# A change to a kernel

A Trainium2 kernel in Tile for eight cores. Each change is traced through the code before it is run; then its result is given, and at the end why.

## The inputs

From the reference program:

~~~python
kernel_name = 'mk_seq_preln_d2_jaxref_r8_228978'
~~~

The reference program's inputs, by name, type and shape, before any split over the cores:

~~~text
L0_attn_x: bfloat16 [8, 512, 128]
L0_attn_Wq: bfloat16 [128, 128]
L0_attn_Wk: bfloat16 [128, 128]
L0_attn_Wv: bfloat16 [128, 128]
L0_attn_Wbeta: bfloat16 [128, 4]
L0_attn_Wo: bfloat16 [128, 128]
L0_attn_g_norm: bfloat16 [32]
L0_ffn_ln1_g: bfloat16 [128]
L0_ffn_ln1_b: bfloat16 [128]
L0_ffn_ln2_g: bfloat16 [128]
L0_ffn_ln2_b: bfloat16 [128]
L0_ffn_wq: bfloat16 [128, 128]
L0_ffn_bq: bfloat16 [128]
L0_ffn_wk: bfloat16 [128, 128]
L0_ffn_bk: bfloat16 [128]
L0_ffn_wv: bfloat16 [128, 128]
L0_ffn_bv: bfloat16 [128]
L0_ffn_wo: bfloat16 [128, 128]
L0_ffn_bo: bfloat16 [128]
L0_ffn_gate_w: bfloat16 [128, 8]
L0_ffn_gate_b: bfloat16 [8]
L0_ffn_w1: bfloat16 [8, 128, 512]
L0_ffn_b1: bfloat16 [8, 512]
L0_ffn_w2: bfloat16 [8, 512, 128]
L0_ffn_b2: bfloat16 [8, 128]
L1_attn_w_qkv: bfloat16 [128, 3072]
L1_attn_w_out: bfloat16 [1024, 128]
L1_attn_b_out: bfloat16 [128]
L1_attn_ln_gamma: bfloat16 [128]
L1_attn_ln_beta: bfloat16 [128]
L1_ffn_w_freq_real: bfloat16 [128, 128]
L1_ffn_w_freq_imag: bfloat16 [128, 128]
L1_ffn_bias: bfloat16 [128]
~~~

## The kernel

This version passes the check below. Parts that the changes do not touch are left out, as marked.

~~~python
import math
import numpy as np
import ml_dtypes
import concourse.tile as tile
import concourse.bass as bass
from concourse import mybir
from concourse.kernels.custom_comms.mesh import tile_mesh_allgather_device
BF = mybir.dt.bfloat16
F32 = mybir.dt.float32
AF = mybir.ActivationFunctionType
OP = mybir.AluOpType
AX = mybir.AxisListType
BIG = -1.0e30
L0_SHIFT = 70.0
L0_LIMIT = 150.0
L1_LIMIT = 76.0
L0_THR = (L0_LIMIT * math.sqrt(8.0)) ** 2
L1_THR = (L1_LIMIT * math.sqrt(32.0) / 128.0) ** 4
def input_shard_spec():
    return {"L0_attn_x": (("core_a", "core_b", "hbm"), None, None)}
def _consts():
    i = np.arange(128)
    cols = {}
    parts = []
    def add(name, a):
        a = np.asarray(a, np.float32).reshape(128, -1)
        cols[name] = (sum(p.shape[1] for p in parts), a.shape[1])
        parts.append(a)
# ... lines 29 to 41 left out
    def addf(name, a):
        a = np.asarray(a, np.float32).reshape(128, -1)
        fcols[name] = (sum(p.shape[1] for p in fparts), a.shape[1])
        fparts.append(a)
# ... lines 46 to 56 left out
def kernel(tc, ins, outs):
    nc = tc.nc
    out = outs[0]
    V, S, G, T, Y = nc.vector, nc.scalar, nc.gpsimd, nc.tensor, nc.sync
# ... lines 61 to 64 left out
    with tc.sbuf_pool(name="w", bufs=1) as wp, tc.sbuf_pool(name="wk", bufs=2) as wk, tc.psum_pool(name="ps", bufs=1) as pp:
        x0 = wp.tile([128, 4, 128], BF, name="x0")
        Y.dma_start(x0[:], ins["L0_attn_x"][0].rearrange("(t p) f -> p t f", p=128))
        wA = wp.tile([128, 388], BF, name="wA")
# ... lines 69 to 72 left out
        cb = wp.tile([128, cbf.shape[1]], BF, name="cb")
        Y.dma_start(cb[:], cbf_d[:, :])
        epst = {}
        for e in (1e-5, 1e-6, 1e-10):
            epst[e] = wp.tile([128, 1], F32, name="eps%d" % len(epst))
            V.memset(epst[e][:], e)
        identt = wp.tile([128, 128], BF, name="identt")
# ... lines 80 to 82 left out
        cfs = wp.tile([128, cf.shape[1]], F32, name="cfs")
        C = lambda n: cb[:, ccol[n][0]:ccol[n][0] + ccol[n][1]]
        CF = lambda n: cfs[:, fcol[n][0]:fcol[n][0] + fcol[n][1]]
        def load(name, shape, src, dt=BF, eng=None):
            t = wp.tile(shape, dt, name=name)
            (eng or Y).dma_start(t[:], src)
            return t
        vecs = ["L0_ffn_ln1_g", "L0_ffn_ln1_b", "L0_ffn_ln2_g", "L0_ffn_ln2_b", "L0_ffn_bq", "L0_ffn_bv"]
        vt = wp.tile([128, 8], BF, name="vt")
        vtf = wp.tile([128, 8], F32, name="vtf")
# ... lines 93 to 102 left out
        rows = wp.tile([128, 4, 128], BF, name="rows")
# ... lines 104 to 108 left out
        WoG = wp.tile([128, 128], BF, name="WoG")
# ... lines 110 to 113 left out
        w1 = load("w1", [128, 8, 512], ins["L0_ffn_w1"].rearrange("e h f -> h e f"))
        w2 = load("w2", [128, 8, 4, 128], ins["L0_ffn_w2"].rearrange("e (c p) h -> p e c h", p=128))
        b1r = load("b1r", [32, 128], ins["L0_ffn_b1"].rearrange("e (c f) -> (e c) f", f=128))
        b2r = wp.tile([40, 128], BF, name="b2r")
# ... lines 118 to 122 left out
        def rep(name, key):
            t = wp.tile([128, 128], BF, name=name)
            Y.dma_start(t[:], ins[key].rearrange("(o f) -> o f", o=1).to_broadcast([128, 128]))
            return t
# ... lines 127 to 130 left out
        def bank(dt=F32, n=512, tag=None):
            bankno[0] += 1
            return pp.tile([128, n], dt, name="bk", tag=tag or ("m", "pva", "m", "pvb")[bankno[0] % 4], bufs=1 if (tag or ("m", "pva", "m", "pvb")[bankno[0] % 4]) != "m" else 2)
        def pair():
            return pp.tile([128, 2, 512], F32, name="pr", tag="sc", bufs=2)
        def row_attention(n, dh, scale, q_of, k_of, mask, v_of, o_of):
            for h in range(n):
                for q in range(4):
                    qm = wk.tile([128, 128], BF, name="sqm", tag="sqm")
# ... lines 140 to 142 left out
                    mx = wk.tile([128, 4], F32, name="smx", tag="smx")
                    V.tensor_reduce(mx[:, 0:1], ps[:], axis=AX.X, op=OP.max)
                    V.tensor_scalar_mul(mx[:, 1:2], mx[:, 0:1], -scale)
                    P = wk.tile([128, 2, 4, 128], BF, name="P", tag="P", bufs=4)[:, 0].rearrange("p a b -> p (a b)")
# ... lines 147 to 151 left out
                    PT_ = wk.tile([128, 2, 4, 128], BF, name="P", tag="P", bufs=4)[:, 0].rearrange("p a b -> p (a b)")
# ... lines 153 to 157 left out
        def flag_reg(cnt, n, name):
            p = bank(tag="m")
            T.matmul(p[0:1, 0:1], lhsT=cnt, rhs=one[0:n, :], start=True, stop=True)
            f = wp.tile([1, 1], mybir.dt.int32, name=name)
            V.tensor_copy(f[:], p[0:1, 0:1])
            return f
        m16 = wp.tile([128, 16], BF, name="m16")
        G.tensor_copy(m16[:], CF("mask16"))
        one = wp.tile([128, 1], BF, name="one")
        G.memset(one[:], 1.0)
        def stats(src, nm):
            st = wk.tile([128, 4, 6], F32, name="st", tag="st")
            mv = wp.tile([128, 4, 2], F32, name="mv" + nm)
            for t in range(4):
                V.bn_stats(st[:, t, :], src[:, t, :])
            for t in range(4):
                V.bn_aggr(mv[:, t, :], st[:, t, :])
            return mv
        def epsc(e):
            return epst[e][:, 0:1]
        def ln(dst, src, eps, scale=1.0):
            S.activation(dst, src, AF.Ln, bias=epsc(eps), scale=scale)
        def mexp(dst):
            S.activation(dst, dst, AF.Exp, scale=-0.5)
        def rsqrt(dst, src, eps, scale=1.0):
            ln(dst, src, eps, scale)
            mexp(dst)
        mv = stats(x0, "a")
        rs = wp.tile([128, 4], F32, name="rsa")
        rsqrt(rs[:], mv[:, :, 1], 1e-5)
        xh = wp.tile([128, 4, 128], BF, name="xh")
        xT = wp.tile([128, 512], BF, name="xT")
# ... lines 190 to 195 left out
        sq = wp.tile([128, 4, 256], BF, name="sq")
        ss = wp.tile([128, 4, 8], F32, name="ss")
# ... lines 198 to 204 left out
        rn = wp.tile([128, 4, 8], F32, name="rn")
        S.activation(rn[:], ss[:], AF.Ln)
        S.activation(rn[:], rn[:], AF.Exp, scale=-0.5)
        be = wp.tile([128, 4, 4], F32, name="be")
# ... lines 209 to 212 left out
        qk = wp.tile([128, 4, 8, 32], BF, name="qk")
        R = wp.tile([128, 4, 2, 4, 32], BF, name="R")
# ... lines 215 to 220 left out
        qT, kT, kbT = [wp.tile([128, 512], BF, name=n) for n in ("qT", "kT", "kbT")]
# ... lines 222 to 226 left out
        Q1 = wp.tile([128, 8, 4, 512], BF, name="Q1")
# ... lines 228 to 232 left out
        XX = wp.tile([128, 2, 2, 8, 32], BF, name="XX")
        L8 = wp.tile([128, 2, 8, 32], BF, name="L8")
        L32 = wp.tile([128, 2, 8, 32], BF, name="L32")
        bcm = lambda m, n: C(m).unsqueeze(1).to_broadcast([128, n, 128])
        bc8 = lambda m: C(m).unsqueeze(1).to_broadcast([128, 8, 32])
        def gram_blocks(lh, rh, evac):
            for hp in range(2):
                pr = pair()
                for t in range(4):
                    for hh in range(2):
                        h = 2 * hp + hh
                        for b in range(4):
                            cs = slice(t * 128 + 32 * b, t * 128 + 32 * b + 32)
                            T.matmul(pr[32 * b:32 * b + 32, hh, t * 32:(t + 1) * 32], lhsT=lh[32 * h:32 * h + 32, cs], rhs=rh[32 * h:32 * h + 32, cs], start=True, stop=True, tile_position=(32 * h, 32 * b))
                ac = wk.tile([128, 8, 32], BF, name="ac", tag="ac", bufs=4)
                S.copy(ac[:].rearrange("p (h t) j -> p h (t j)", h=2), pr[:, :, 0:128])
                evac(hp, ac[:])
        def ev_a(f, a):
            V.tensor_tensor(L8[:, f], a, bc8("m8"), OP.mult)
            G.tensor_tensor(L32[:, f], a, bc8("m32"), OP.mult)
            V.tensor_tensor(XX[:, f, 0], a, bc8("m1"), OP.mult)
            V.tensor_tensor(XX[:, f, 0], XX[:, f, 0], bc8("id"), OP.add)
        def ev_at(f, a):
            V.tensor_tensor(XX[:, f, 1], a, bc8("m1t"), OP.mult)
            V.tensor_tensor(XX[:, f, 1], XX[:, f, 1], bc8("id"), OP.add)
        def gram(lh, rh, evac):
            for hp in range(2):
                pr = pair()
                for t in range(4):
                    for hh in range(2):
                        h = 2 * hp + hh
                        sl = slice(32 * h, 32 * h + 32)
                        T.matmul(pr[:, hh, t * 128:(t + 1) * 128], lhsT=lh[sl, t * 128:(t + 1) * 128], rhs=rh[sl, t * 128:(t + 1) * 128], start=True, stop=True)
                evac(hp, pr[:].rearrange("p h (t j) -> p (h t) j", j=128))
        def diag(out, lhsT, rhs):
            for q in range(8):
                for b in range(4):
                    sl = slice(32 * b, 32 * b + 32)
                    T.matmul(out[sl, q, :], lhsT=lhsT[sl, q, :], rhs=rhs[sl, q, :], start=True, stop=True, tile_position=(32 * b, 32 * b))
# ... lines 272 to 278 left out
        for L, last in ((L8, False), (L32, True)):
            NT = wk.tile([128, 2, 8, 32], BF, name="NT", tag="NT")
# ... lines 281 to 285 left out
            for it in range(2):
                for f in range(2):
                    p = bank()
                    diag(v32(p, 0), NT[:, f], Yc[f])
                    y = wk.tile([128, 8, 32], BF, name="Yh", tag="Yh", bufs=6)
                    V.tensor_tensor(y[:], XX[:, f, 0], v32(p, 0), OP.subtract)
                    Yc[f] = y[:]
            if not last:
                XN = wk.tile([128, 2, 2, 8, 32], BF, name="XN", tag="XN")
            else:
                gram(kbT, kT, lambda hp, p: S.copy(hv(Af, hp), p))
                X32T = wk.tile([128, 2, 8, 32], BF, name="X32T", tag="X32T")
# ... lines 298 to 305 left out
            if not last:
                XX = XN
        pt = bank(BF)
        T.transpose(pt[:, 0:32], b1r[:], ident[0:32, 0:32])
        b1T = wp.tile([128, 32], F32, name="b1T")
        V.tensor_copy(b1T[:], pt[:, 0:32])
        nb = wp.tile([128, 32], F32, name="nb")
        V.tensor_scalar_mul(nb[:], b1T[:], -1.0)
        nbr = wp.tile([128, 32], F32, name="nbr")
        V.tensor_scalar(nbr[:], nb[:], 0.0, -1.0, OP.max, OP.mult)
        RB = wp.tile([128, 8, 4, 40], BF, name="RB")
        RA = wp.tile([128, 4, 4, 40], BF, name="RA")
        nbo = wp.tile([128, 32], F32, name="nbo")
        V.tensor_scalar(nbo[:], b1T[:], 0.0, -1.0, OP.max, OP.mult)
        RBo = wp.tile([128, 8, 40], BF, name="RBo")
# ... lines 321 to 348 left out
        U0 = wp.tile([128, 4, 4, 32], F32, name="U0")
        W = wp.tile([128, 4, 4, 32], BF, name="W")
        WT = wp.tile([128, 4, 128], BF, name="WT")
        Z = Z0
        for it in range(3):
# ... lines 354 to 376 left out
            Z = Zn
# ... lines 378 to 382 left out
        U = wp.tile([128, 4, 128], BF, name="U")
        Sb = wp.tile([128, 4, 128], BF, name="Sb")
# ... lines 385 to 401 left out
        x1, xl = [wp.tile([128, 4, 128], F32, name=n) for n in ("x1", "xl")]
        hnT = wp.tile([128, 512], BF, name="hnT")
        hsum = wp.tile([128, 4], F32, name="hsum")
        osq, on, oT = [wp.tile([128, 4, 128], d, name=n) for n, d in (("osq", F32), ("on", BF), ("oT", BF))]
        oss, r1, v2 = [wp.tile([128, 4, n], F32, name=m) for m, n in (("oss", 4), ("r1", 1), ("v2", 1))]
        mv = wp.tile([128, 4, 2], F32, name="mvb")
        xh2 = wp.tile([128, 4, 128], BF, name="xh2")
        def chunk(t):
            o = po2[t // 2][:, t % 2, 0:128]
            d = {}
            def a0():
                S.activation(osq[:, t], o, AF.Square)
                V.tensor_reduce(oss[:, t], osq[:, t].rearrange("p (g d) -> p g d", d=32), axis=AX.X, op=OP.add)
            def a1():
                rsqrt(oss[:, t], oss[:, t], 1e-5, scale=1.0 / 32)
                V.tensor_tensor(on[:, t].rearrange("p (h d) -> p h d", d=32), o.rearrange("p (g d) -> p g d", d=32), oss[:, t].unsqueeze(2).to_broadcast([128, 4, 32]), OP.mult)
            def a2():
                pt = bank(BF, tag="m")
                T.transpose(pt[:, 0:128], on[:, t], ident)
                S.copy(oT[:, t], pt[:, 0:128])
            def a3():
                py = bank(tag="pvb")
                T.matmul(py[:, 0:128], lhsT=oT[:, t], rhs=WoG[:], start=True, stop=True)
                V.tensor_tensor(x1[:, t], py[:, 0:128], x0[:, t], OP.add)
            def a4():
                st = wk.tile([128, 6], F32, name="st2", tag="st2")
                V.bn_stats(st[:], x1[:, t])
                V.bn_aggr(mv[:, t], st[:])
            def a5():
                ln(v2[:, t], mv[:, t, 1:2], 1e-10, scale=1.0 + 1e-5)
                mexp(v2[:, t])
                V.tensor_scalar(xh2[:, t], x1[:, t], mv[:, t, 0:1], v2[:, t], OP.subtract, OP.mult)
            def a6():
                pt = bank(BF, tag="pva")
                T.transpose(pt[:, 0:128], xh2[:, t], ident)
                S.activation(hnT[:, t * 128:(t + 1) * 128], pt[:, 0:128], AF.Identity, bias=b1c, scale=g1, accum_out=hsum[:, t:t + 1])
# ... lines 438 to 443 left out
        hbar = wp.tile([128, 4], BF, name="hbar")
# ... lines 445 to 447 left out
        kbar = wp.tile([128, 1], F32, name="kbar")
        V.tensor_reduce(kbar[:], pk[:, 0:4], axis=AX.X, op=OP.add)
        KT = wp.tile([128, 512], BF, name="KT")
        QT = wp.tile([128, 512], BF, name="QT")
# ... lines 452 to 457 left out
        n2 = wp.tile([16, 2], F32, name="n2")
        for i, src in enumerate((QT, KT)):
            sq_ = wk.tile([128, 512], BF, name="qs", tag="qs")
# ... lines 461 to 465 left out
        cntb = wp.tile([16, 1], BF, name="cntb")
# ... lines 467 to 472 left out
        Va = wp.tile([128, 4, 16, 9], BF, name="Va")
# ... lines 474 to 479 left out
        bvp = wp.tile([128, 128], BF, name="bvp")
# ... lines 481 to 483 left out
        cb0 = wp.tile([128, 128], BF, name="cb0")
        V.tensor_tensor(cb0[:], pc[:, 0:128], bo_r, OP.add)
        nsh = wp.tile([128, 1], F32, name="nsh")
        G.memset(nsh[:], -L0_SHIFT)
        e0T = wp.tile([128, 128], BF, name="e0T")
# ... lines 489 to 491 left out
        with tc.If(unsafe > 0):
            ob_s = wk.tile([128, 4, 128], BF, name="ob_s", tag="ob_s", bufs=1)
# ... lines 494 to 496 left out
            with tc.For_i(0, 4) as i:
                flat = lambda a: a.rearrange("p o d -> p (o d)")
                obq = wk.tile([128, 128], BF, name="obq", tag="obq")
# ... lines 500 to 502 left out
                oq = wk.tile([128, 128], BF, name="obT", tag="obT")
# ... lines 504 to 513 left out
        ORD = {mybir.EngineType.PE, mybir.EngineType.Activation}
        class Pipe:
            def __init__(self):
                self.todo = []
                self.now = 0
                self.seq = 0
            def later(self, fns, first=1, step=1, pre=False, at=None):
                for i, f in enumerate(fns):
                    self.seq += 1
                    self.todo.append((self.now + (at[i] if at else first + i * step), self.seq, f, pre))
            def due(self, now, pre):
                run = sorted(x for x in self.todo if x[0] <= now and x[3] == pre)
                self.todo = [x for x in self.todo if x not in run]
                for x in run:
                    x[2]()
            def go(self, units, scale, bias):
                scs = {}
                def score(i):
                    if i < len(units):
                        scs[i] = pair()
                        units[i][0](scs[i])
                with tc.manual_schedule(engines=ORD):
                    self.now = -2
                    self.due(-1, False)
                    score(0)
                    score(1)
                    for i, (_, pvf) in enumerate(units):
                        self.now = i
                        P = wk.tile([128, 2, 4, 128], BF, name="P", tag="P", bufs=4)
                        S.activation(P[:].rearrange("p k h q -> p k (h q)"), scs.pop(i)[:], AF.Exp, scale=scale, bias=bias)
                        self.due(i, True)
                        score(i + 2)
                        self.due(i, False)
                        pvf(P)
                    n = len(units)
                    while self.todo:
                        self.now = n
                        self.now = n
                        self.due(n, True)
                        self.due(n, False)
                        n += 1
        yadd = wp.tile([128, 4, 128], F32, name="yadd")
        G.memset(yadd[:], 0.0)
        x2 = wp.tile([128, 4, 128], F32, name="x2")
        x12 = wp.tile([128, 4, 128], F32, name="x12")
        hn2T = wp.tile([128, 512], BF, name="hn2T")
        ohT = wp.tile([128, 512], BF, name="ohT")
        b2f = wp.tile([40, 128], F32, name="b2f")
        b2x = wp.tile([128, 128], BF, name="b2x")
        G.memset(b2x[:], 0.0)
        b2r32 = wp.tile([40, 128], F32, name="b2r32")
        b2y = wp.tile([128, 128], BF, name="b2y")
        G.memset(b2y[:], 0.0)
        wr32, wi32, win, re, imn = [wp.tile([128, 128], F32, name=n) for n in ("wr32", "wi32", "win", "re", "imn")]
# ... lines 568 to 570 left out
        M = wp.tile([128, 128], BF, name="M")
        tr2 = wp.tile([128, 8], F32, name="tr2")
        cntc = wp.tile([32, 1], BF, name="cntc")
        flagc = []
        def const_c(g):
            d = {}
            def f0():
                pg = bank(tag="m")
                for i in range(2):
                    w = wqkv[:, i * 1024 + g * 128:i * 1024 + (g + 1) * 128]
                    T.matmul(pg[:, i * 128:(i + 1) * 128], lhsT=w, rhs=w, start=True, stop=True)
                d["G"] = gg = wk.tile([128, 2, 128], BF, name="gg", tag="gg")
                V.tensor_tensor(gg[:], pg[:, 0:256].rearrange("p (i j) -> p i j", i=2), C("blk").unsqueeze(1).to_broadcast([128, 2, 128]), OP.mult)
            def f1():
                gg = d["G"]
                pg = bank(tag="m")
                for i in range(2):
                    T.matmul(pg[:, i * 128:(i + 1) * 128], lhsT=gg[:, i], rhs=gg[:, 1 - i], start=True, stop=True)
                pt_ = wk.tile([128, 128], F32, name="ptr", tag="ptr")
                V.tensor_copy(pt_[:], pg[:, 128:256])
                V.tensor_tensor(pt_[:], pt_[:], pg[:, 0:128], OP.mult)
                V.tensor_reduce(tr2[:, g:g + 1], pt_[:], axis=AX.X, op=OP.add)
            return [f0, f1]
        def const_flag():
            pg = bank(tag="m")
            T.matmul(pg[0:4, 0:8], lhsT=CF("mask4"), rhs=tr2[:], start=True, stop=True)
            c8 = wk.tile([4, 8], F32, name="c8", tag="c8")
            V.tensor_scalar(c8[:], pg[0:4, 0:8], L1_THR, None, OP.is_gt)
            V.tensor_reduce(cntc[0:4, :], c8[:], axis=AX.X, op=OP.max)
            flagc.append(flag_reg(cntc[0:4, :], 4, "flagc"))
        hold_b = {}
        def const_b2(part):
            def f():
                if part == 0:
                    hold_b["p"] = bank(tag="pvb")
                pt = hold_b["p"]
                e = part
                for c in range(4):
                    o = (e % 2) * 128
                    T.matmul(pt[0:40, o:o + 128], lhsT=RB[:, e, c, :], rhs=w2[:, e, c, :], start=(e == 0 and c == 0), stop=True, skip_group_check=True)
                    if e % 2:
                        T.matmul(pt[0:40, 256:384], lhsT=RA[:, e // 2, c, :], rhs=w2[:, e, c, :], start=False, stop=True, skip_group_check=True)
                if part == 7:
                    V.tensor_tensor(b2r32[:], pt[0:40, 0:128], b2r[:], OP.add)
                    for x, o in ((b2x, 128), (b2y, 256)):
                        V.tensor_tensor(b2f[:], pt[0:40, o:o + 128], b2r32[:], OP.add)
                        V.tensor_copy(x[0:40, :], b2f[:])
                        V.tensor_tensor(x[32:40, :], b2f[32:40, :], x[32:40, :], OP.subtract)
            return f
        def const_m(l0, r0, l1, r1, dst, mul):
            def f():
                pf = bank(tag="m")
                T.matmul(pf[:, 0:128], lhsT=l0[:], rhs=CF(r0), start=True, stop=False)
                T.matmul(pf[:, 0:128], lhsT=l1[:], rhs=CF(r1), start=False, stop=True)
                V.tensor_scalar_mul(dst[:], pf[:, 0:128], mul)
            return f
        pipe = Pipe()
        K1 = wp.tile([128, 8, 512], BF, name="K1")
        V1 = wp.tile([128, 4, 32, 33], BF, name="V1")
        G.memset(V1[:, :, :, 32:33], 1.0)
        def projK(g, eng, lo=0, hi=512):
            p = bank(tag="m")
            T.matmul(p[:, lo:hi], lhsT=wqkv[:, 1024 + g * 128:1024 + (g + 1) * 128], rhs=xcT[:, lo:hi], start=True, stop=True)
            eng(K1[:, g, lo:hi], p[:, lo:hi])
        def projQ(g, eng, lo=0, hi=512, pool=2):
            p = bank(tag="m")
            T.matmul(p[:, lo:hi], lhsT=wqkv[:, g * 128:(g + 1) * 128], rhs=xcT[:, lo:hi], start=True, stop=True)
            qs = wk.tile([128, 512], BF, name="qs", tag="qs")
            eng(qs[:, lo:hi], p[:, lo:hi])
            for h in range(4):
                e = G if h >= pool else V
                e.tensor_scalar(Q1[:, g, h, lo:hi], qs[:, lo:hi], CF("mask4")[:, h:h + 1], 1.0, OP.mult, OP.mult)
        def projV(t, c, eng):
            p = bank(tag="m")
            T.matmul(p[:], lhsT=xcT[:, t * 128:(t + 1) * 128], rhs=wqkv[:, 2048 + c * 512:2048 + (c + 1) * 512], start=True, stop=True)
            eng(V1[:, t, c * 16:(c + 1) * 16, 0:32], p[:].rearrange("p (h d) -> p h d", d=32))
        mine = wp.tile([128, 4, 128], BF, name="mine")
        every = [wp.tile([128, 8, 128], BF, name="every%d" % q) for q in range(4)]
        OT = [wp.tile([128, 8, 128], BF, name="OT%d" % q) for q in range(4)]
        def flushB(q, pv):
            d = {}
            def s0():
                v = pv[:, 0:144].rearrange("p (h d) -> p h d", d=9)
                rc = wk.tile([128, 16], F32, name="rc", tag="rc")
                V.reciprocal(rc[:], v[:, :, 8])
                ob = wk.tile([128, 128], BF, name="ob", tag="ob")
                V.tensor_tensor(ob[:].rearrange("p (h d) -> p h d", d=8), v[:, :, 0:8], rc[:].unsqueeze(2).to_broadcast([128, 16, 8]), OP.mult)
                d["ob"] = ob
            def s1():
                pt = bank(BF, tag="m")
                T.transpose(pt[:, 0:128], d["ob"][:], ident)
                obT = wk.tile([128, 128], BF, name="obT", tag="obT")
                V.tensor_copy(obT[:], pt[:, 0:128])
                d["obT"] = obT
            def s2():
                p = bank(tag="m")
                T.matmul(p[:, 0:128], lhsT=d["obT"][:], rhs=wo[:], start=True, stop=False)
                T.matmul(p[:, 0:128], lhsT=e0T[:], rhs=cb0[:], start=False, stop=True)
                V.tensor_tensor(x2[:, q, :], p[:, 0:128], xl[:, q, :], OP.add)
                st = wk.tile([128, 6], F32, name="st2", tag="st2")
                d["mv"] = mv = wk.tile([128, 2], F32, name="mv2", tag="mv2")
                V.bn_stats(st[:], x2[:, q, :])
                V.bn_aggr(mv[:], st[:])
                G.tensor_tensor(x12[:, q, :], x1[:, q, :], x2[:, q, :], OP.add)
            def s3a():
                d["r"] = wk.tile([128, 1], F32, name="r2", tag="r2")
                ln(d["r"][:], d["mv"][:, 1:2], 1e-5)
            def s3():
                r = d["r"]
                mexp(r[:])
                xn = wk.tile([128, 128], BF, name="xn", tag="xn")
                V.tensor_scalar(xn[:], x2[:, q, :], d["mv"][:, 0:1], r[:, 0:1], OP.subtract, OP.mult)
                d["xn"] = xn
            def s4():
                pt = bank(BF, tag="m")
                T.transpose(pt[:, 0:128], d["xn"][:], ident)
                V.tensor_scalar(hn2T[:, q * 128:(q + 1) * 128], pt[:, 0:128], g2, b2c, OP.mult, OP.add)
            def s5():
                pl = bank(tag="m")
                T.matmul(pl[:, 0:8], lhsT=hn2T[:, q * 128:(q + 1) * 128], rhs=gw[:], start=True, stop=False)
                T.matmul(pl[:, 0:8], lhsT=e0T[:], rhs=gb_r, start=False, stop=True)
                lg = wk.tile([128, 8], F32, name="lg", tag="lg")
                V.tensor_copy(lg[:], pl[:, 0:8])
                mx = wk.tile([128, 8], F32, name="mx", tag="mx")
                ix = wk.tile([128, 8], mybir.dt.uint32, name="ix", tag="ix")
                ixf = wk.tile([128, 1], F32, name="ixf", tag="ixf")
                V.max(mx[:], lg[:])
                V.max_index(ix[:], mx[:], lg[:])
                V.tensor_copy(ixf[:], ix[:, 0:1])
                oh = wk.tile([128, 128], BF, name="oh", tag="oh")
                V.tensor_scalar(oh[:], CF("slot"), ixf[:, 0:1], None, OP.is_equal)
                d["oh"] = oh
            def s6():
                HM[q] = hm = wk.tile([128, 8, 128], BF, name="hm", tag="hm")
                for eh in range(2):
                    pt = bank(tag="m")
                    for e in range(4):
                        T.matmul(pt[:, e * 128:(e + 1) * 128], lhsT=d["oh"][:, 4 * eh + e:4 * eh + e + 1].to_broadcast([128, 128]), rhs=ident, start=True, stop=True)
                    V.tensor_tensor(hm[:, 4 * eh:4 * eh + 4, :], pt[:].rearrange("p (e t) -> p e t", e=4), hn2T[:, q * 128:(q + 1) * 128].unsqueeze(1).to_broadcast([128, 4, 128]), OP.mult)
            def s7():
                pt = bank(BF, tag="m")
                T.transpose(pt[:, 0:128], d["oh"][:], ident)
                V.tensor_copy(ohT[:, q * 128:(q + 1) * 128], pt[:, 0:128])
            return [s0, s1, s2, s3a, s3, s4, s5, s6, s7]
        HM = {}
        PY = {}
        x3 = wp.tile([128, 4, 128], F32, name="x3")
        xc = wp.tile([128, 4, 128], BF, name="xc")
        xcT = wp.tile([128, 512], BF, name="xcT")
        def moe(q):
            mds = {}
            def step(e):
                def f():
                    if e < 8:
                        pm = bank(tag="m")
                        for c in range(4):
                            T.matmul(pm[:, c * 128:(c + 1) * 128], lhsT=w1[:, e, c * 128:(c + 1) * 128], rhs=HM[q][:, e, :], start=True, stop=True)
                        mds[e] = md = wk.tile([128, 4, 128], BF, name="md", tag="md", bufs=4)
                        V.tensor_tensor(md[:], pm[:].rearrange("p (c t) -> p c t", c=4), nb[:, 4 * e:4 * e + 4].unsqueeze(2).to_broadcast([128, 4, 128]), OP.max)
                    if e == 2:
                        PY[q] = PY[0] if q else bank(tag="pvb")
                    if e > 1:
                        o = q * 128
                        for c in range(4):
                            T.matmul(PY[q][:, o:o + 128], lhsT=mds[e - 2][:, c, :], rhs=w2[:, e - 2, c, :], start=(e == 2 and c == 0 and q == 0), stop=False, skip_group_check=True)
                        if e == 9:
                            T.matmul(PY[q][:, o:o + 128], lhsT=ohT[:, q * 128:(q + 1) * 128], rhs=b2x[:], start=False, stop=True, skip_group_check=True)
                return f
            return [step(e) for e in range(10)]
        def moe2(q):
            mds = {}
            def step(k):
                def f():
                    if k < 4:
                        pms = (bank(tag="m"), pair()[:, 0, :])
                        md = mds[k] = [wk.tile([128, 4, 128], BF, name="md%d" % x, tag="md%d" % x, bufs=2) for x in range(2)]
                        for x in range(2):
                            for c in range(4):
                                T.matmul(pms[x][:, c * 128:(c + 1) * 128], lhsT=w1[:, 2 * k + x, c * 128:(c + 1) * 128], rhs=HM[q][:, 2 * k + x, :], start=True, stop=True)
                        V.tensor_tensor(md[0][:], pms[0][:].rearrange("p (c t) -> p c t", c=4), nb[:, 8 * k:8 * k + 4].unsqueeze(2).to_broadcast([128, 4, 128]), OP.max)
                        for c in range(4):
                            S.activation(md[1][:, c, :], pms[1][:, c * 128:(c + 1) * 128], AF.Relu, bias=b1T[:, 8 * k + 4 + c:8 * k + 5 + c])
                    if k == 1:
                        PY[q] = bank(tag=("pva", "pvb")[q - 2])
                    if k > 0:
                        for x in range(2):
                            for c in range(4):
                                T.matmul(PY[q][:, 0:128], lhsT=mds[k - 1][x][:, c, :], rhs=w2[:, 2 * k - 2 + x, c, :], start=(k == 1 and x == 0 and c == 0), stop=False, skip_group_check=True)
                        if k == 4:
                            T.matmul(PY[q][:, 0:128], lhsT=ohT[:, q * 128:(q + 1) * 128], rhs=b2y[:], start=False, stop=True, skip_group_check=True)
                return f
            return [step(k) for k in range(5)]
        def after_moe(q):
            d = {}
            def s0():
                o = q * 128 if q < 2 else 0
                V.tensor_tensor(x3[:, q, :], PY[q][:, o:o + 128], x12[:, q, :], OP.add)
                st = wk.tile([128, 6], F32, name="st5", tag="st5")
                d["mv"] = mv = wk.tile([128, 2], F32, name="mv5", tag="mv5", bufs=4)
                V.bn_stats(st[:], x3[:, q, :])
                V.bn_aggr(mv[:], st[:])
            def s1a():
                d["r"] = wk.tile([128, 1], F32, name="r5", tag="r5", bufs=4)
                ln(d["r"][:], d["mv"][:, 1:2], 1e-5)
            def s1():
                r = d["r"]
                mexp(r[:])
                V.tensor_scalar(xc[:, q, :], x3[:, q, :], d["mv"][:, 0:1], r[:, 0:1], OP.subtract, OP.mult)
            def s2():
                pt = bank(BF, tag="m")
                T.transpose(pt[:, 0:128], xc[:, q, :], ident)
                V.tensor_copy(xcT[:, q * 128:(q + 1) * 128], pt[:, 0:128])
            return [s0, s1a, s1, s2]
        units = []
        for q in range(4):
            hold = {}
            for g in range(4):
                for hf in range(2):
                    def sc_(sc, q=q, g=g, hf=hf):
                        for kk in range(2):
                            kt = 2 * hf + kk
                            T.matmul(sc[:, kk, :], lhsT=KT[:, kt * 128:(kt + 1) * 128], rhs=Qm[:, 4 * g:4 * g + 4, q * 128:(q + 1) * 128], start=True, stop=True)
                    def pv_f(P, q=q, g=g, hf=hf, hold=hold):
                        if g == 0 and hf == 0:
                            hold["pv"] = bank(tag="pva")
                        pv = hold["pv"]
                        for kk in range(2):
                            for h in range(4):
                                o = (4 * g + h) * 9
                                T.matmul(pv[:, o:o + 9], lhsT=P[:, kk, h, :], rhs=Va[:, 2 * hf + kk, 4 * g + h, :], start=(g == 0 and hf == 0 and kk == 0 and h == 0), stop=True, skip_group_check=True)
                        if g == 3 and hf == 1:
                            pipe.later(flushB(q, pv), at=(1, 2, 3, 4, 5, 6, 7, 8, 9) if q < 3 else (1, 2, 3, 4, 4, 5, 6, 7, 8))
                            if q < 2:
                                pipe.later(moe(q), first=9, pre=True)
                            elif q == 2:
                                pipe.later(moe2(q), first=10)
                                pipe.later(after_moe(0), first=14)
                                pipe.later(after_moe(1), first=15)
                                pipe.later(after_moe(2), first=17)
                            else:
                                pipe.later(moe2(q), first=8)
                                pipe.later([lambda: projK(0, S.copy, 0, 384), lambda: projQ(0, V.tensor_copy, 0, 384, pool=3)], at=(12, 12))
                                pipe.later(after_moe(3), first=13)
                                pipe.later([lambda t=t: projV(t, 0, (S.copy, V.tensor_copy)[t % 2]) for t in range(3)], at=(13, 13, 14))
                    units.append((sc_, pv_f))
        for g in range(8):
            pipe.later(const_c(g), first=2 * g + 1)
        pipe.later([const_flag], first=18)
        pipe.later([const_b2(i) for i in range(8)], first=2, step=2)
        pipe.later([const_m(wr32, "cos", wi32, "sin", re, 1.0), const_m(win, "sin", wi32, "cos", imn, -1.0), const_m(re, "cos", imn, "sin", M, 1.0 / 128)], first=19, step=2)
        pipe.go(units, 1.0 / math.sqrt(8.0), nsh[:, 0:1])
        pipe = Pipe()
        def flushC(qs_, gs, pv):
            d = {}
            n = len(qs_) * len(gs) * 4
            def s0():
                v = pv[:, 0:n * 33].rearrange("p (h d) -> p h d", d=33)
                rc = wk.tile([128, n], F32, name="rc1", tag="rc1")
                V.reciprocal(rc[:], v[:, :, 32])
                ob = wk.tile([128, n // 4, 128], BF, name="ob1", tag="ob1", bufs=3)
                V.tensor_tensor(ob[:].rearrange("p a (h d) -> p (a h) d", d=32), v[:, :, 0:32], rc[:].unsqueeze(2).to_broadcast([128, n, 32]), OP.mult)
                d["ob"] = ob
            def s1():
                pt = bank(BF, tag="m")
                i = 0
                for q in qs_:
                    for g in gs:
                        T.transpose(pt[:, i * 128:(i + 1) * 128], d["ob"][:, i, :], ident)
                        i += 1
                i = 0
                for q in qs_:
                    V.tensor_copy(OT[q][:, gs[0]:gs[0] + len(gs), :], pt[:, i * 128:(i + len(gs)) * 128].rearrange("p (g q) -> p g q", q=128))
                    i += len(gs)
            return [s0, s1]
        def norm_a(src, d, nm):
            st = wk.tile([128, 6], F32, name="st3", tag="st3")
            d[nm] = mv = wk.tile([128, 2], F32, name="mv3", tag="mv3", bufs=4)
            V.bn_stats(st[:], src)
            V.bn_aggr(mv[:], st[:])
        def norm_l(eps, d, nm):
            d[nm + "r"] = wk.tile([128, 1], F32, name="r4", tag="r4", bufs=4)
            ln(d[nm + "r"][:], d[nm][:, 1:2], eps)
        def norm_b(dst, src, d, nm):
            r = d[nm + "r"]
            mexp(r[:])
            V.tensor_scalar(dst, src, d[nm][:, 0:1], r[:, 0:1], OP.subtract, OP.mult)
        def finish(q):
            d = {}
            def s0():
                d["y"] = y = wk.tile([128, 128], F32, name="y", tag="y")
                py = bank(tag="m")
                for g in range(8):
                    T.matmul(py[:, 0:128], lhsT=OT[q][:, g, :], rhs=wout[:, g, :], start=(g == 0), stop=False)
                T.matmul(py[:, 0:128], lhsT=e0T[:], rhs=bout_r, start=False, stop=True)
                V.tensor_tensor(y[:], py[:, 0:128], yadd[:, q, :], OP.add)
                norm_a(y[:], d, "a")
            def s1():
                yn = wk.tile([128, 128], F32, name="yn", tag="yn")
                norm_b(yn[:], d["y"][:], d, "a")
                V.tensor_tensor(yn[:], yn[:], gam[:], OP.mult)
                x4 = wk.tile([128, 128], F32, name="x4", tag="x4")
                V.tensor_tensor(x4[:], yn[:], x3b[:, q, :], OP.add)
                d["x4"] = x4
                norm_a(x4[:], d, "b")
            def s2():
                xn = wk.tile([128, 128], BF, name="xn4", tag="xn4")
                norm_b(xn[:], d["x4"][:], d, "b")
                d["xn"] = xn
            def s3():
                pt = bank(BF, tag="m")
                T.transpose(pt[:, 0:128], d["xn"][:], ident)
                d["xnT"] = xnT = wk.tile([128, 128], BF, name="xnT", tag="xnT")
                V.tensor_copy(xnT[:], pt[:, 0:128])
            def s4():
                pz = bank(tag="m")
                T.matmul(pz[:, 0:128], lhsT=d["xnT"][:], rhs=M[:], start=True, stop=False)
                T.matmul(pz[:, 0:128], lhsT=e0T[:], rhs=bf_r, start=False, stop=True)
                V.tensor_tensor(mine[:, q, :], pz[:, 0:128], d["x4"][:], OP.add)
                with tc.collective(replica_groups=[list(range(8))], shared_outs=[every[q][:]], sems=1) as cc:
                    (recv,) = cc.sems
                    cc.remote_dma_broadcast_einops(every[q][:], mine[:, q, :], remote_sem=recv, repeat="R p f -> S p R f")
                    cc.wait_inc(recv, 16, acquire=[every[q][:]])
                Y.dma_start(out[:, q * 128:(q + 1) * 128, :].rearrange("r p f -> p r f"), every[q][:])
            return [s0, lambda: norm_l(1e-6, d, "a"), s1, lambda: norm_l(1e-5, d, "b"), s2, s3, s4]
        unsafe = nc.values_load(flagc[0][0:1, 0:1], min_val=0, max_val=4)
        with tc.If(unsafe > 0):
            with tc.For_i(0, 8) as i:
# ... lines 898 to 904 left out
                V.tensor_copy(V1[:, :, 0:4, 0:32], p[:].rearrange("p (t h d) -> p t h d", t=4, d=32))
                row_attention(4, 32, 32.0 ** -0.5, lambda h, q: Q1[:, 0, 0, q * 128:(q + 1) * 128], lambda h: K1[:, 0, :], lambda h: CF("mask4")[:, h:h + 1],
                              lambda kt, h: V1[:, kt, h, 0:32], lambda h, q: OT[q][:, 0, h * 32:h * 32 + 32])
                for q in range(4):
                    pt = bank(BF, tag="m")
                    T.transpose(pt[:, 0:128], OT[q][:, 0, :], ident)
                    oq = wk.tile([128, 128], BF, name="obT", tag="obT")
                    V.tensor_copy(oq[:], pt[:, 0:128])
                    py = bank(tag="pva")
                    T.matmul(py[:, 0:128], lhsT=oq[:], rhs=wout[:, bass.ds(i, 1), :].rearrange("p o d -> p (o d)"), start=True, stop=True)
                    V.tensor_tensor(yadd[:, q, :], yadd[:, q, :], py[:, 0:128], OP.add)
# ... lines 916 to 918 left out
            V.memset(V1[:, :, :, 0:32], 0.0)
        projK(0, S.copy, 384, 512)
        projV(3, 0, V.tensor_copy)
        projQ(0, S.copy, 384, 512)
        x3b = wp.tile([128, 4, 128], F32, name="x3b")
        for q in range(4):
# ... lines 925 to 927 left out
        for g in range(8):
            hold = {}
            for kt in range(4):
                def sc_(sc, g=g, kt=kt):
                    for j in range(2):
                        T.matmul(sc[:, j, :], lhsT=K1[:, g, kt * 128:(kt + 1) * 128], rhs=Q1[:, g, :, j * 128:(j + 1) * 128], start=True, stop=True)
                def pv_f(P, g=g, kt=kt, hold=hold):
                    if kt == 0:
                        hold["pv"] = bank(tag=("pva", "pvb")[g % 2])
                    pv = hold["pv"]
                    for j in range(2):
                        for h in range(4):
                            o = (j * 4 + h) * 33
                            T.matmul(pv[:, o:o + 33], lhsT=P[:, j, h, :], rhs=V1[:, kt, 4 * g + h, :], start=(kt == 0 and j == 0 and h == 0), stop=True, skip_group_check=True)
                    if kt == 0 and g == 0:
                        projK(1, vcp)
                        projQ(1, vcp)
                    if kt == 2 and g < 6:
                        projQ(g + 2, vcp)
                    if kt == 3 and g < 6:
                        projK(g + 2, vcp)
                    if g in (1, 2) and kt < 2:
                        projV(2 * (g - 1) + kt, 1, vcp)
                    if kt == 3:
                        pipe.later(flushC((0, 1), (g,), pv), step=2)
                        if g == 7:
                            pipe.later(finish(0), first=5, step=2)
                            pipe.later(finish(1), first=8, step=2)
                units.append((sc_, pv_f))
        for q in (2, 3):
            hold = {}
            for g in range(8):
                for hf in range(2):
                    def sc_(sc, q=q, g=g, hf=hf):
                        for kk in range(2):
                            kt = 2 * hf + kk
                            T.matmul(sc[:, kk, :], lhsT=K1[:, g, kt * 128:(kt + 1) * 128], rhs=Q1[:, g, :, q * 128:(q + 1) * 128], start=True, stop=True)
                    def pv_f(P, q=q, g=g, hf=hf, hold=hold):
                        if g % 2 == 0 and hf == 0:
                            hold["pv"] = bank(tag=("pva", "pvb")[(g // 2) % 2])
                        pv = hold["pv"]
                        for kk in range(2):
                            for h in range(4):
                                o = ((g % 2) * 4 + h) * 33
                                T.matmul(pv[:, o:o + 33], lhsT=P[:, kk, h, :], rhs=V1[:, 2 * hf + kk, 4 * g + h, :], start=(g % 2 == 0 and hf == 0 and kk == 0 and h == 0), stop=True, skip_group_check=True)
                        if g % 2 == 1 and hf == 1:
                            pipe.later(flushC((q,), (g - 1, g), pv), step=2)
                            if g == 7:
                                pipe.later(finish(q), first=5, step=2)
                    units.append((sc_, pv_f))
        pipe.go(units, 32.0 ** -0.5, 0.0)
~~~

## The check

Each version is built for the chip and then run in the instruction-level simulator with its race detector on. The run must end, and the outputs must be finite and agree with the reference within bounds. A version can fail by a data race, a semaphore race, a deadlock, NaN or inf, wrong values, a read of memory that it has not written, or a refusal by the build. The simulator fills memory that was never written with NaN and refuses most reads of bytes that still belong to an earlier tile. Tile gives a tile its slot at its first write; tiles of one tag take their slots in the order in which the code first writes them, while other ready work may be reordered; a deadlock over slots is found when the kernel is built.

## Change 1, to the kernel above

~~~diff
--- before.py
+++ after.py
@@ -717,26 +717,30 @@
         x3 = wp.tile([128, 4, 128], F32, name="x3")
         xc = wp.tile([128, 4, 128], BF, name="xc")
         xcT = wp.tile([128, 512], BF, name="xcT")
+        PO = (0, 0, 128, 128)
         def moe(q):
             mds = {}
-            def step(e):
+            def first(e):
                 def f():
-                    if e < 8:
-                        pm = bank(tag="m")
-                        for c in range(4):
-                            T.matmul(pm[:, c * 128:(c + 1) * 128], lhsT=w1[:, e, c * 128:(c + 1) * 128], rhs=HM[q][:, e, :], start=True, stop=True)
-                        mds[e] = md = wk.tile([128, 4, 128], BF, name="md", tag="md", bufs=4)
-                        V.tensor_tensor(md[:], pm[:].rearrange("p (c t) -> p c t", c=4), nb[:, 4 * e:4 * e + 4].unsqueeze(2).to_broadcast([128, 4, 128]), OP.max)
-                    if e == 2:
-                        PY[q] = PY[0] if q else bank(tag="pvb")
-                    if e > 1:
-                        o = q * 128
-                        for c in range(4):
-                            T.matmul(PY[q][:, o:o + 128], lhsT=mds[e - 2][:, c, :], rhs=w2[:, e - 2, c, :], start=(e == 2 and c == 0 and q == 0), stop=False, skip_group_check=True)
-                        if e == 9:
-                            T.matmul(PY[q][:, o:o + 128], lhsT=ohT[:, q * 128:(q + 1) * 128], rhs=b2x[:], start=False, stop=True, skip_group_check=True)
+                    pm = bank(tag="m")
+                    for c in range(4):
+                        T.matmul(pm[:, c * 128:(c + 1) * 128], lhsT=w1[:, e, c * 128:(c + 1) * 128], rhs=HM[q][:, e, :], start=True, stop=True)
+                    mds[e] = md = wk.tile([128, 4, 128], BF, name="md", tag="md", bufs=3)
+                    V.tensor_tensor(md[:], pm[:].rearrange("p (c t) -> p c t", c=4), nb[:, 4 * e:4 * e + 4].unsqueeze(2).to_broadcast([128, 4, 128]), OP.max)
                 return f
-            return [step(e) for e in range(10)]
+            def second(e):
+                def f():
+                    if e == 0:
+                        PY[q] = bank(tag="pvb")
+                    for c in range(4):
+                        T.matmul(PY[q][:, 0:128], lhsT=mds[e][:, c, :], rhs=w2[:, e, c, :], start=(e == 0 and c == 0), stop=False, skip_group_check=True)
+                    if e == 7:
+                        T.matmul(PY[q][:, 0:128], lhsT=ohT[:, q * 128:(q + 1) * 128], rhs=b2x[:], start=False, stop=True, skip_group_check=True)
+                return f
+            steps = [first(0)]
+            for e in range(8):
+                steps += ([first(e + 1)] if e < 7 else []) + [second(e)]
+            return steps
         def moe2(q):
             mds = {}
             def step(k):
@@ -751,19 +755,19 @@
                         for c in range(4):
                             S.activation(md[1][:, c, :], pms[1][:, c * 128:(c + 1) * 128], AF.Relu, bias=b1T[:, 8 * k + 4 + c:8 * k + 5 + c])
                     if k == 1:
-                        PY[q] = bank(tag=("pva", "pvb")[q - 2])
+                        PY[q] = bank(tag="pva") if q == 1 else PY[q - 2]
                     if k > 0:
                         for x in range(2):
                             for c in range(4):
-                                T.matmul(PY[q][:, 0:128], lhsT=mds[k - 1][x][:, c, :], rhs=w2[:, 2 * k - 2 + x, c, :], start=(k == 1 and x == 0 and c == 0), stop=False, skip_group_check=True)
+                                T.matmul(PY[q][:, PO[q]:PO[q] + 128], lhsT=mds[k - 1][x][:, c, :], rhs=w2[:, 2 * k - 2 + x, c, :], start=(q == 1 and k == 1 and x == 0 and c == 0), stop=False, skip_group_check=True)
                         if k == 4:
-                            T.matmul(PY[q][:, 0:128], lhsT=ohT[:, q * 128:(q + 1) * 128], rhs=b2y[:], start=False, stop=True, skip_group_check=True)
+                            T.matmul(PY[q][:, PO[q]:PO[q] + 128], lhsT=ohT[:, q * 128:(q + 1) * 128], rhs=b2y[:], start=False, stop=True, skip_group_check=True)
                 return f
             return [step(k) for k in range(5)]
         def after_moe(q):
             d = {}
             def s0():
-                o = q * 128 if q < 2 else 0
+                o = PO[q]
                 V.tensor_tensor(x3[:, q, :], PY[q][:, o:o + 128], x12[:, q, :], OP.add)
                 st = wk.tile([128, 6], F32, name="st5", tag="st5")
                 d["mv"] = mv = wk.tile([128, 2], F32, name="mv5", tag="mv5", bufs=4)
@@ -799,25 +803,25 @@
                                 o = (4 * g + h) * 9
                                 T.matmul(pv[:, o:o + 9], lhsT=P[:, kk, h, :], rhs=Va[:, 2 * hf + kk, 4 * g + h, :], start=(g == 0 and hf == 0 and kk == 0 and h == 0), stop=True, skip_group_check=True)
                         if g == 3 and hf == 1:
-                            pipe.later(flushB(q, pv), at=(1, 2, 3, 4, 5, 6, 7, 8, 9) if q < 3 else (1, 2, 3, 4, 4, 5, 6, 7, 8))
-                            if q < 2:
-                                pipe.later(moe(q), first=9, pre=True)
+                            pipe.later(flushB(q, pv), at=(1, 2, 3, 5, 6, 8, 9, 11, 12) if q < 3 else (1, 2, 3, 4, 5, 6, 7, 9, 10))
+                            if q == 0:
+                                pipe.later(moe(q), first=12)
                             elif q == 2:
-                                pipe.later(moe2(q), first=10)
-                                pipe.later(after_moe(0), first=14)
-                                pipe.later(after_moe(1), first=15)
-                                pipe.later(after_moe(2), first=17)
-                            else:
-                                pipe.later(moe2(q), first=8)
-                                pipe.later([lambda: projK(0, S.copy, 0, 384), lambda: projQ(0, V.tensor_copy, 0, 384, pool=3)], at=(12, 12))
-                                pipe.later(after_moe(3), first=13)
-                                pipe.later([lambda t=t: projV(t, 0, (S.copy, V.tensor_copy)[t % 2]) for t in range(3)], at=(13, 13, 14))
+                                pipe.later(moe2(1), first=9)
+                                pipe.later(moe2(2), first=14)
+                                pipe.later(after_moe(0), first=16)
+                                pipe.later(after_moe(1), first=17)
+                                pipe.later(after_moe(2), first=21)
+                            elif q == 3:
+                                pipe.later(moe2(q), first=11)
+                                pipe.later([lambda: projK(0, S.copy, 0, 384), lambda: projQ(0, V.tensor_copy, 0, 384, pool=3)], at=(15, 15))
+                                pipe.later(after_moe(3), first=16)
+                                pipe.later([lambda t=t: projV(t, 0, (S.copy, V.tensor_copy)[t % 2]) for t in range(3)], at=(16, 16, 17))
                     units.append((sc_, pv_f))
         for g in range(8):
             pipe.later(const_c(g), first=2 * g + 1)
         pipe.later([const_flag], first=18)
         pipe.later([const_b2(i) for i in range(8)], first=2, step=2)
-        pipe.later([const_m(wr32, "cos", wi32, "sin", re, 1.0), const_m(win, "sin", wi32, "cos", imn, -1.0), const_m(re, "cos", imn, "sin", M, 1.0 / 128)], first=19, step=2)
         pipe.go(units, 1.0 / math.sqrt(8.0), nsh[:, 0:1])
         pipe = Pipe()
         def flushC(qs_, gs, pv):
@@ -975,4 +979,5 @@
                             if g == 7:
                                 pipe.later(finish(q), first=5, step=2)
                     units.append((sc_, pv_f))
+        pipe.later([const_m(wr32, "cos", wi32, "sin", re, 1.0), const_m(win, "sin", wi32, "cos", imn, -1.0), const_m(re, "cos", imn, "sin", M, 1.0 / 128)], first=38, step=3)
         pipe.go(units, 32.0 ** -0.5, 0.0)
~~~

### Trace

1. Hunks in order.
 - `PO = (0, 0, 128, 128)`: the output column of each q in its PSUM tile.
 - `moe`: split into `first(e)` (an "m" bank, then `md`, bufs 4 to 3) and `second(e)` (`PY[q]` in "pvb", `b2x`); 16 steps.
 - `moe2`: q=1 takes "pva", q=2 and 3 reuse `PY[q - 2]` at column 128; `start` only for q=1.
 - `after_moe`: reads at `PO[q]`.
 - Unit callbacks: `flushB` times, `moe` only for q=0, `moe2` for 1, 2, 3, new times for `after_moe`, `projK`, `projQ`, `projV`.
 - `const_m`: moved from the first pipe to the second, `first=38, step=3`.

2. Time base. `later` stores `self.now + ...`, and `due` runs entries with `x[0] <= now` sorted by (time, seq). The last unit of q has index 8q+7, so now is 7, 15, 23, 31. After unit 31 the `while self.todo` loop goes on with n = 32, 33, and so on.
 - flushB(0): 8, 9, 10, 12, 13, 15, 16, 18 (s6), 19.
 - flushB(1): s6 at 26, s7 at 27.
 - flushB(2): s6 at 34, s7 at 35.
 - flushB(3): s0 at 32, s6 at 40, s7 at 41.
 - moe(0): 19 to 34. moe2(1): 32 to 36. moe2(2): 37 to 41. moe2(3): 42 to 46.

3. Can the two slots of "hm" block? HM[2] is first written at 34 and needs HM[0] finished. The last reader is `first(7)`; the step order is first(0) 19, first(1) 20, second(0) 21, ..., first(7) 32, second(6) 33, second(7) 34. HM[0] ends at 32. HM[3] at 40 needs HM[1], last read by moe2(1) k=3 at 35. Both free in time.

4. Do three "md" slots suffice? `first(e + 1)` runs before `second(e)`, so two are live. "md0" and "md1" have bufs=2, and each k writes before k-1 is read: two live. The three moe2 calls do not overlap (36 < 37, 41 < 42).

5. "pvb": const_b2 runs at 2, 4, ..., 16 and its part 7 reads `pt` at 16. PY[0] is first written at 21, behind it. "pva": the pv of q=3 is last read by flushB(3) s0 at 32; moe2(1) k=1 asks for "pva" at 33. The order is right, and no later work is needed to free it.

6. Does the shared bank accumulate correctly? second(0) has `start=(e == 0 and c == 0)`. By the Trainium skill's PSUM page this clears the written bits of the whole 2 KiB bank in the written quadrants, here all four since the output has 128 partitions. Columns 128:256 therefore have clear bits, and moe2(2), which never starts, overwrites there first and then adds. The same holds for PY[1] (start at k=1, q=1) and PY[3]. after_moe(0) reads PY[0] at 39 while moe2(2) writes the same tile at 38 to 41; those are two engines on one tile in one bank, a pair that Tile orders. Reads come after finished sums: PY[0] 34 then 39, PY[1] 36 then 40, PY[2] 41 then 44, PY[3] 46 then 47.

7. Which bias rows belong to q=1? moe2 uses Relu with `b1T` on odd experts and `b2y`, made from `RA`; moe uses `nb` throughout and `b2x`. q=1 now takes both the moe2 arithmetic and `b2y`, so the pairing is kept.

8. moe2 takes `pair()` from tag "sc", bufs 2. The last score is issued at i=29, and the last pair is consumed at i=31 by the Exp; moe2 first runs at 32. No clash with scores.

9. xcT, the join with the next phase. Its writer is after_moe's s2: `V.tensor_copy(xcT[:, q * 128:(q + 1) * 128], pt[:, 0:128])`, fourth of `[s0, s1a, s1, s2]`.
 - after_moe(0), 23+16: 39 to 42, s2 at 42.
 - after_moe(1), 23+17: 40 to 43, s2 at 43.
 - after_moe(2), 23+21: 44, 45, 46, s2 at 47.
 - after_moe(3), 31+16: 47 to 50, s2 at 50.
 The readers are `projK(0, S.copy, 0, 384)` and `projQ(0, ..., 0, 384, pool=3)` at (15, 15), so 31+15 = 46. Their matmul has `rhs=xcT[:, lo:hi]`, that is columns 0:384. Columns 256:384 belong to q=2 and are written at 47.

10. Does seq or `<=` rescue this? At n=46, `due` runs after_moe(2) s1, moe2(3) k=4, projK, projQ. s2 carries time 47 and is not in `run`. In the old timing, after_moe(2) was 40 to 43 and projK 43, with the earlier seq on s2, so the write came first. Now the read is emitted first. Tile's dependencies follow program order: the later copy becomes a write after the read, not a source for it.

11. Is there an earlier write of those columns? `xcT = wp.tile([128, 512], BF, name="xcT")` is made just before `moe`, and s2 is its only printed writer before that point. The pool has bufs=1 and the tile its own name, so nothing fills columns 256:384. The PE reads never-written SBUF, NaN in the simulator. The result would land in K1[:, 0, 256:384] and Q1, and the later `projK(0, S.copy, 384, 512)` does not redo those columns.

12. projV: t=0, 1 at 47 and t=2 at 48, after s2 of q=2 at 47. Closed.

13. const_m in the second pipe: a fresh Pipe has now = 0, so 38, 41, 44. The first reader of M is finish(0) s4 at 31+5+12 = 48. M is ready.

14. Weighing: slots, banks, accumulation and the const_m move hold. The projK and projQ read at 46, one step before the copy at 47, is certain on every schedule because program order itself is wrong. The forecast is a read of unwritten xcT columns; NaN further on would be its consequence.

Verdict before the run: it reads memory that it has not written, or goes out of bounds (chance of passing: 3 in 100).

### Result

The version read memory that it had not written, or went out of bounds.

~~~text
concourse.bass_interp.WorkerFailure: Worker process crashed during simulation: 1 (exit code 1), 2 (exit code 1), 3 (exit code 1), 4 (exit code 1), 5 (exit code 1), 6 (exit code 1), 7 (exit code 1), 8 (exit code 1)
Worker 1 raised RuntimeError: Attempt to read data for sbuf tensor xcT_1698 (id: 161) accessed memory that's partially uninitialized
(The other workers' errors are in this exception's `raised`, and on stderr.)
~~~

## Trying a fix

Steps 9 to 11 already found it. The `xcT` that the message calls partially uninitialized is the tile whose columns 256:384 `projK` and `projQ` read at 46, through `at=(15, 15)`, while `after_moe(2)` s2 writes them only at 47.

~~~diff
--- before.py
+++ after.py
@@ -815,5 +815,5 @@
                             elif q == 3:
                                 pipe.later(moe2(q), first=11)
-                                pipe.later([lambda: projK(0, S.copy, 0, 384), lambda: projQ(0, V.tensor_copy, 0, 384, pool=3)], at=(15, 15))
+                                pipe.later([lambda: projK(0, S.copy, 0, 384), lambda: projQ(0, V.tensor_copy, 0, 384, pool=3)], at=(16, 16))
                                 pipe.later(after_moe(3), first=16)
                                 pipe.later([lambda t=t: projV(t, 0, (S.copy, V.tensor_copy)[t % 2]) for t in range(3)], at=(16, 16, 17))
~~~

Both projections now run at 31+16 = 47. `after_moe(2)` was queued at unit 23, so its s2 has the lower seq and is emitted first in that step. The copies for q=0 and q=1 come at 42 and 43. Each projection still evacuates its own "m" bank before more are needed, and no tile is added. What remains is a second fault behind the first; none is visible. Chance of passing: 88 in 100.

The patched version passed the check.

The run confirms that placing the projections at 47, behind the copy by its lower seq, removes the refused read; the patched version was not run on a chip. It cures the fault and adds no order beyond what the data needs. It gives up one step of lead: the projections now share step 47 with the first `projV` calls. `after_moe(2)` at `first=20` would be another place by the code's arithmetic, not run.

## Why change 1 failed

The deciding rule is the code's: `due` emits only entries with `x[0] <= now` and the `pre` asked for, in (time, seq) order, and Tile takes its dependencies from the order emitted. The copy and the projections all have `pre=False`. In the original kernel the last step of `after_moe(2)` and the projections both fell at 43, and the copy's lower seq put it first.

A chip would be harmed too: `K1` and `Q1` for group 0 would take values computed from stale bytes (not run).

The trace in hindsight. Steps 9 to 11 decided it and hold. The result is the one that step 14 forecast; the refusal came before any NaN could be reported. Step 7 rests partly on left-out lines, as the filling of `RA` and `RB` is not printed. Step 13 assumes that `units` is emptied before the second pipe, which no printed line shows. The pass of the patched version shows no second fault behind the first under this check.

To carry over. When a hand-written schedule shifts times, recompute for each shared tile the step of the last partial write against the step of the first read that spans it, and where the two are equal check the queueing order that breaks the tie.
